# A change to a kernel

A Trainium2 kernel in Tile for eight cores. Each change is traced through the code before it is run; then its result is given, and at the end why.

## The inputs

From the reference program:

~~~python
kernel_name = 'mk_adj_preln_d2_adj_1024_4aee23'
def setup_float32(seed: int = 0):
    np.random.seed(seed)
    _w = jnp.asarray
    def _rec_inputs():
        import jax
        import jax.numpy as jnp
        _gk = jax.random.key(0)
        x = -0.0003929 + 0.9999 * jax.random.normal(jax.random.fold_in(_gk, 1), (32, 512, 1024), jnp.float32)
        _a = jax.random.bernoulli(jax.random.fold_in(_gk, 2), 0.015625, (512, 512))
        _a = jnp.logical_or(_a, jnp.swapaxes(_a, -1, -2))
        _a = jnp.logical_or(_a, jnp.eye(512, dtype=bool))
        _af = _a.astype(jnp.float32)
        _af = _af * jax.random.uniform(jax.random.fold_in(_gk, 3), (512, 512), jnp.float32, 0.05, 0.198159)
        adj = _af
        return x, adj
    x, adj = _rec_inputs()
    def _L0_gnn_setup():
        import jax, jax.numpy as jnp
        import numpy as np
        NEG_SLOPE = 0.01
        key = jax.random.key(0)
        k1, k2, k3, k4, k5 = jax.random.split(key, 5)
        B, C, N, O = (32, 512, 1024, 512)
        x = jax.random.normal(k1, (B, C, N), dtype=jnp.float32)
        wq = jax.random.normal(k2, (C,), dtype=jnp.float32) * (1.0 / np.sqrt(C))
        wk = jax.random.normal(k3, (C,), dtype=jnp.float32) * (1.0 / np.sqrt(C))
        wm = jax.random.normal(k4, (O, C), dtype=jnp.float32) * (1.0 / np.sqrt(C))
        bm = jax.random.normal(k5, (O,), dtype=jnp.float32) * 0.01
        return {'x': x, 'wq': wq, 'wk': wk, 'wm': wm, 'bm': bm}
    _L0_gnn_all = _L0_gnn_setup()
    _L0_gnn_in = {k: v for k, v in _L0_gnn_all.items() if k in ('wq', 'wk', 'bm', )}
    del _L0_gnn_all
    def _L1_gnn_setup():
        import jax, jax.numpy as jnp
        import numpy as np
        DIM = 199
        K_HOP = 3
        def _khop_support(n, k):
            A = np.eye(n, dtype=np.float64)
            idx = np.arange(n)
            A[idx, (idx + 1) % n] = 1.0
            A[(idx + 1) % n, idx] = 1.0
            S = np.linalg.matrix_power(A, k)
            return (S > 0).astype(np.float32)
        key = jax.random.key(0)
        kx, kk = jax.random.split(key)
        batch, n, f = (256, DIM, 1024)
        x = jax.random.normal(kx, (batch, n, f), dtype=jnp.float32)
        support = jnp.asarray(_khop_support(n, K_HOP))
        limit = float(np.sqrt(6.0 / (n + n)))
        kernel = jax.random.uniform(kk, (n, n), minval=-limit, maxval=limit, dtype=jnp.float32)
        bias = jnp.zeros((f,), dtype=jnp.float32)
        return {'x': x, 'support': support, 'kernel': kernel, 'bias': bias}
    _L1_gnn_all = _L1_gnn_setup()
    _L1_gnn_in = {k: v for k, v in _L1_gnn_all.items() if k in ('bias', )}
    del _L1_gnn_all
    return {
        "x": x,
        "adj": adj,
        "L0_gnn_wq": _L0_gnn_in["wq"],
        "L0_gnn_wk": _L0_gnn_in["wk"],
        "L0_gnn_bm": _L0_gnn_in["bm"],
        "L1_gnn_bias": _L1_gnn_in["bias"],
    }
def setup_inputs():
    return {k: jnp.asarray(v).astype(jnp.bfloat16) for k, v in setup_float32(0).items()}
~~~

## The kernel

This version passes the check below.

~~~python
import concourse.bass as bass
from concourse import mybir
from concourse.libnrt import get_dma_mask_from_physical, logical_to_physical_core_id, PhysicalAddress
from concourse.masks import make_identity
BF = mybir.dt.bfloat16
F32 = mybir.dt.float32
AF = mybir.ActivationFunctionType
ALU = mybir.AluOpType
AX = mybir.AxisListType
NB = 4
C = 512
N = 1024
P = 128
KC = C // P
NJ = N // P
HB = 512
EPS = 1e-5
WARM = (8, 4)
FULL = slice(0, N)
PRM = {
    "E1": [[0, 1, 1, 0, 0, 0, 0, 0], [0, 1, 1, 0, 0, 0, 1, 0], [1, 0, 1, 1, 1, 0, 1, 0], [1, 1, 1, 0, 1, 0, 1, 1]],
    "E2": [[1, 1, 0, 0, 1, 1, 0, 1], [0, 0, 1, 0, 1, 0, 0, 0], [1, 1, 0, 1, 0, 1, 0, 1], [1, 1, 0, 1, 1, 0, 1, 0]],
    "UVD": [[0, 0, 1, 0], [0, 1, 0, 1], [1, 0, 0, 0], [0, 0, 0, 1]],
    "HD": [[0, 0, 0, 0], [0, 1, 0, 1], [0, 1, 0, 0], [1, 1, 0, 0]],
    "RA": [[1, 0, 1, 0], [1, 1, 0, 1], [1, 0, 0, 0], [0, 0, 0, 0]],
    "GD": [[1, 0, 0, 0], [0, 0, 0, 0], [0, 0, 0, 0], [0, 0, 0, 0]],
    "T": [49.4, 73.6, 88.3, 131.9],
    "chain": [-78.9, 43.4, 60.8, 76.0],
    "ln1": [[-30.9, -62.8, -55.8, -47.2], [-16.2, 2.6, -15.0, -14.0], [112.3, 25.3, 109.0, 137.0], [200.9, 190.5, 124.3, 176.4]],
    "E": [-70.4, 84.7, 102.6, 59.0],
    "Estep": [7.7, 1.7, 4.9, 4.9],
    "G": [[-3.9, -52.0, 7.0, 22.0], [-49.4, 15.3, 9.2, -0.1], [27.7, 71.2, 80.4, 18.3], [226.3, 231.6, 181.7, 215.5]],
    "psq": [-53.4, -28.7, 77.7, 98.9],
    "l1": [49.3, 81.1, 103.0, 200.6],
    "y": [38.3, -5.9, -68.8, -73.8],
    "ao": [19.3, -31.6, -47.8, -81.7],
    "bias": [115.6, 123.7, -63.0, 15.9],
    "z": [-64.9, -14.1, 3.0, 39.4],
    "W": [15.9, 76.9],
    "enter": -99.0,
    "l1x": 146.0,
    "lo": [[2.1 * c + .5 * (m if c < 3 else (m + 1) % 4) for m in range(4)] for c in range(4)],
    "enters": [36.0, 86.0],
    "TA": [1, 1],
}
def input_shard_spec():
    return {"x": (("core_a", "core_b", "hbm"), None, None)}
def _rank0(arm):
    base = arm.logical - arm.logical % 8
    phys = logical_to_physical_core_id(base, arm.node_id_4, trn_type="TRN2")
    pa = PhysicalAddress.from_phys(phys, node_id=arm.node_id_4)
    return pa, get_dma_mask_from_physical(arm.pa.phys, phys)
def _incs(arm):
    res = {}
    for r in range(1, 8):
        ph = logical_to_physical_core_id(arm.logical + r, arm.node_id_4, trn_type="TRN2")
        res[r] = bin(get_dma_mask_from_physical(ph, arm.pa.phys)).count("1")
    return res
LAT = {"PE": 0.19, "DVE": 0.14, "ACT": 0.14, "POOL": 0.09, "X": 0.0, "N": 0.0}
SAME = {"PE": 0.0, "DVE": 0.13, "ACT": 0.12, "POOL": 0.1, "X": 0.0, "N": 0.0}
class Plan:
    def __init__(self):
        self.ops = []
        self.w = {}
        self.r = {}
    def add(self, eng, dur, due, reads, writes, fn, at=0.0):
        i = len(self.ops)
        deps = set()
        for k in reads:
            if k in self.w:
                deps.add(self.w[k])
        for k in writes:
            if k in self.w:
                deps.add(self.w[k])
            deps.update(self.r.get(k, ()))
        for k in reads:
            self.r.setdefault(k, set()).add(i)
        for k in writes:
            self.w[k] = i
            self.r[k] = set()
        deps.discard(i)
        self.ops.append((eng, dur, due, deps, fn, at, writes))
    def order(self):
        n = len(self.ops)
        users = [[] for _ in range(n)]
        left = [0] * n
        for i, o in enumerate(self.ops):
            left[i] = len(o[3])
            for d in o[3]:
                users[d].append(i)
        ready = {e: {} for e in LAT}
        free = {e: 0.0 for e in LAT}
        start, end = [0.0] * n, [0.0] * n
        def release(i):
            eng, _, _, deps, _, at, _ = self.ops[i]
            t = at
            for d in deps:
                de = self.ops[d][0]
                t = max(t, end[d] + (SAME[eng] if de == eng else LAT[de]))
            ready[eng][i] = t
        for i in range(n):
            if not left[i]:
                release(i)
        out = []
        while True:
            best = None
            for e, q in ready.items():
                if not q:
                    continue
                t = max(free[e], min(q.values()))
                if best is None or t < best[0]:
                    best = (t, e)
            if best is None:
                break
            t, e = best
            q = ready[e]
            i = min((k for k, v in q.items() if v <= t + 1e-9), key=lambda k: (self.ops[k][2], k))
            del q[i]
            start[i] = t
            end[i] = t + self.ops[i][1]
            free[e] = end[i]
            out.append(i)
            for u in users[i]:
                left[u] -= 1
                if not left[u]:
                    release(u)
        assert len(out) == n
        return sorted(out, key=lambda k: (start[k], k)), start, end
class Env:
    pass
def build(v):
    nc = v.nc
    pl = Plan()
    add = pl.add
    def T(b):
        return PRM["T"][b]
    add("X", 0, 0, [], ["adj"], None, 3.2)
    for b in range(NB):
        for c in range(KC):
            add("X", 0, 0, [], [("x", b, c)], None, (1.65, 4.0, 4.8, 5.6)[c] if b == 0 else 7.05 + .8 * (4 * b - 4 + c))
    add("DVE", .1, 0, [], ["warm"], lambda: nc.vector.memset(v.warm[:], 0.0))
    add("DVE", .1, 0, [], ["sel0"], lambda: nc.vector.memset(v.sel[:], 0.0))
    add("DVE", .01, 0, [], ["nhalf"], lambda: nc.vector.memset(v.nhalf[:], -0.5))
    add("DVE", .01, 0, [], ["ones1"], lambda: nc.vector.memset(v.ones1[:], 1.0))
    add("DVE", .05, 0, [], ["onesb"], lambda: nc.vector.memset(v.onesb[:], 1.0))
    add("DVE", .14, 1, [], ["D"], lambda: nc.vector.memset(v.D[:], 0.0))
    add("DVE", .14, 1, [], ["Dz"], lambda: nc.vector.memset(v.Dz[:], 0.0))
    add("DVE", .1, 0, [], ["onesf"], lambda: nc.vector.memset(v.onesf[:], 1.0))
    add("POOL", .4, 0, [], ["ident"], lambda: make_identity(nc, v.ident[:]))
    add("POOL", 1.95, 0, ["sel0"], ["sel"], lambda: nc.gpsimd.affine_select(
        out=v.sel[:], in_=v.sel[:], compare_op=ALU.not_equal, fill=1.0, base=0,
        pattern=[[-1, 2 * NJ], [0, P]], channel_multiplier=1))
    add("POOL", .5, 0, [], ["identf"], lambda: make_identity(nc, v.identf[:]))
    add("DVE", .07, T(0) + 5, [], ["bm"], lambda: nc.vector.tensor_copy(v.bm[:], v.bm16[:]), 6.0)
    add("POOL", 4.0, PRM["W"][1], ["adj"], ["W"], lambda: nc.gpsimd.tensor_tensor(v.W[:], v.adj_sb[:], v.adj_sb[:], op=ALU.mult), PRM["W"][0])
    def warm_up(n, due, reads):
        def f():
            for i in range(n):
                nc.tensor.matmul(v.uc[:, 0:C], v.warm[:, 0:P], v.warm[:], start=i == 0, stop=i == n - 1)
        add("PE", .33 * n, due, ["warm"] + reads, ["uc"], f)
    warm_up(WARM[0], 0, [])
    def transposes():
        for c in range(KC):
            for o in range(KC):
                nc.tensor.transpose(v.pt()[:, c, o * P:(o + 1) * P], v.adj_sb[:, o, c * P:(c + 1) * P], v.ident[:])
    add("PE", .9, 3, ["adj", "ident"], ["A0"], transposes)
    warm_up(WARM[1], 6, ["A0"])
    for g in range(2):
        eng = nc and (nc.scalar.copy if PRM["TA"][g] else nc.vector.tensor_copy)
        add("ACT" if PRM["TA"][g] else "DVE", .9 if PRM["TA"][g] else .6, 4, ["A0"], [("adjT", g)],
            lambda g=g, eng=eng: eng(v.adjT[:, 2 * g:2 * g + 2, :], v.pt()[:, 2 * g:2 * g + 2, :]))
    def ln_scal(key, due, mv, ve, rstd, nmr, st):
        add("DVE", .08, due, [(key, "st", 0), (key, "st", 1)], [(key, "mv")], lambda: nc.vector.bn_aggr(mv, st))
        add("POOL", .175, due, [(key, "mv")], [(key, "ve")], lambda: nc.gpsimd.tensor_scalar(ve, mv[:, 1:2], EPS, None, op0=ALU.add))
        add("POOL", .505, due, [(key, "ve"), "nhalf"], [(key, "rstd")], lambda: nc.gpsimd.tensor_tensor(rstd, ve, v.nhalf[:], op=ALU.pow))
        add("POOL", .235, due, [(key, "mv"), (key, "rstd")], [(key, "nmr")],
            lambda: nc.gpsimd.tensor_scalar(nmr, mv[:, 0:1], rstd, -1.0, op0=ALU.mult, op1=ALU.mult))
    def ln_smalls(key):
        w = v.lnw[:, v.nln(), :]
        return w[:, 12:14], w[:, 14:15], w[:, 15:16], w[:, 16:17], w[:, 0:12].rearrange("p (a b) -> p a b", a=2)
    def normed(key, due, src, dst, rk, wk, rstd, nmr, on_dve):
        r = [rk, (key, "rstd"), (key, "nmr")]
        if on_dve:
            add("DVE", .46, due, r, [(key, "n")], lambda: nc.vector.tensor_scalar(dst, src, rstd, nmr, op0=ALU.mult, op1=ALU.add))
            add("DVE", .34, due, [(key, "n")], [wk], lambda: nc.vector.tensor_scalar(dst, dst, 0.0, None, op0=ALU.max))
        else:
            add("ACT", 1.135, due, r, [wk], lambda: nc.scalar.activation(dst, src, AF.Relu, bias=nmr, scale=rstd))
    def ln1(b, c, due, on_dve=False):
        key = ("ln1", b, c)
        mv, ve, rstd, nmr, st = ln_smalls(key)
        x, h = v.x[b], v.h[b % 2]
        for s in range(2):
            add("DVE", .603, due, [("x", b, c)], [(key, "st", s)], lambda s=s: nc.vector.bn_stats(st[:, s, :], x[:, c, s * HB:(s + 1) * HB]))
        ln_scal(key, due, mv, ve, rstd, nmr, st)
        normed(key, due, x[:, c, :], h[:, c, :], ("x", b, c), ("h", b % 2, c), rstd, nmr, on_dve)
    def psq(b, c, due):
        h = v.h[b % 2]
        def f():
            for j in range(NJ):
                nc.tensor.matmul(v.uc[:, 2 * j:2 * j + 2], h[:, c, j * P:(j + 1) * P], v.wqk[:, :, c],
                                 start=c == 0 and j == 0, stop=c == KC - 1 and j == NJ - 1, skip_group_check=True)
        add("PE", .24, due, [("h", b % 2, c)], ["uc", ("psq", b, c)], f)
    def bcast(D, q0, rk, dst, s, slot, wk, due, on_dve=False):
        pu = v.uc if slot == "uc" else v.uz
        add("PE", .269, due, [rk, "onesb"], [slot],
            lambda: nc.tensor.matmul(pu[:], v.onesb[:], D[:, q0 + 4 * s:q0 + 4 * s + 4, :], start=True, stop=True))
        if on_dve:
            add("DVE", .6, due, [slot], [wk], lambda: nc.vector.tensor_copy(dst[:, s * HB:(s + 1) * HB], pu[:]))
        else:
            add("ACT", .48, due, [slot], [wk], lambda: nc.scalar.copy(dst[:, s * HB:(s + 1) * HB], pu[:]))
    def spread(nr, src, D, rk, wk, due):
        add("DVE", .07 + .53 * nr / 8, due, [rk, "sel"], [wk], lambda: nc.vector.tensor_tensor(
            D[0:nr, 0:nr, :], v.sel[0:nr, 0:nr, :], src.unsqueeze(1).to_broadcast([nr, nr, P]), op=ALU.mult))
    def chain(b, due):
        w = v.chw[:, b, :]
        qk = w[:, 0:16].rearrange("p (j t) -> p j t", t=2)
        m1, qm, t2m, uv, dq, AC = w[:, 16:17], w[:, 17:18], w[:, 18:34], w[:, 34:50], w[:, 50:58], w[:, 58:74].rearrange("p (t j) -> p t j", t=2)
        mx, uvT = v.mx[b], v.uvT[b]
        K = ("ch", b)
        add("DVE", .08, due, ["uc"], [(K, "qk")], lambda: nc.vector.tensor_copy(qk, v.uc[:, 0:16].rearrange("p (j t) -> p j t", t=2)))
        add("DVE", .08, due, [(K, "qk")], [(K, "m1")], lambda: nc.vector.tensor_reduce(m1, qk[:, :, 0], axis=AX.X, op=ALU.max))
        add("PE", .13, due, [(K, "m1"), "identf"], ["uc"], lambda: nc.tensor.transpose(v.uc[0:1, 0:P], m1, v.identf[:]))
        add("DVE", .2, due, ["uc"], [(K, "mx")], lambda: nc.vector.tensor_reduce(mx[:], v.uc[0:1, 0:P], axis=AX.X, op=ALU.max))
        add("PE", .16, due, [(K, "mx"), "onesf"], ["uc"], lambda: nc.tensor.matmul(v.uc[:, 0:1], v.onesf[:], mx[:], start=True, stop=True))
        add("DVE", .07, due, ["uc"], [(K, "qm")], lambda: nc.vector.tensor_copy(qm, v.uc[:, 0:1]))
        add("DVE", .135, due, [(K, "qm"), (K, "qk")], [(K, "ta")], lambda: nc.vector.tensor_scalar(t2m[:, 0:NJ], qk[:, :, 1], qm, 0.0, op0=ALU.add, op1=ALU.min))
        add("DVE", .135, due, [(K, "qm"), (K, "qk")], [(K, "tb")], lambda: nc.vector.tensor_scalar(t2m[:, NJ:], qk[:, :, 1], qm, 0.0, op0=ALU.add, op1=ALU.max))
        add("DVE", .135, due, [(K, "qm"), (K, "qk")], [(K, "dq")], lambda: nc.vector.tensor_scalar(dq, qk[:, :, 0], qm, None, op0=ALU.subtract))
        add("ACT", .1, due, [(K, "ta")], [(K, "u")], lambda: nc.scalar.activation(uv[:, 0:NJ], t2m[:, 0:NJ], AF.Exp, scale=0.99))
        add("ACT", .1, due, [(K, "tb")], [(K, "v")], lambda: nc.scalar.activation(uv[:, NJ:], t2m[:, NJ:], AF.Exp, scale=-0.99))
        add("ACT", .1, due + .01, [(K, "dq")], [("C", b)], lambda: nc.scalar.activation(AC[:, 1, :], dq, AF.Exp, scale=0.01))
        add("ACT", .1, due + .01, [(K, "dq")], [("A", b)], lambda: nc.scalar.activation(AC[:, 0, :], dq, AF.Exp, scale=1.0))
        add("PE", .13, due, [(K, "u"), (K, "v"), "identf"], ["uc"], lambda: nc.tensor.transpose(v.uc[0:2 * NJ, 0:P], uv, v.identf[:]))
        add("DVE", .2, due, ["uc"], [(K, "uvT")], lambda: nc.vector.tensor_copy(uvT[:], v.uc[0:2 * NJ, 0:P]))
        spread(2 * NJ, uvT[:], v.D, (K, "uvT"), "D", due)
        for i in (1, 0):
            for s in range(2):
                bcast(v.D, i * NJ, "D", v.UV[b % 2][i], s, "uz" if b == 0 and s == 1 else "uc", ("UV", b % 2, i, s), due + .02,
                      on_dve=PRM["UVD"][b][(1 - i) * 2 + s])
        v.AC[b] = AC
    def e_chunk(b, j, due):
        AC, (U, V), E = v.AC[b], v.UV[b % 2], v.E[b % 2]
        i = v.ne()
        t1, t2 = v.t1[i % 3], v.t2[i % 3]
        rv = [("UV", b % 2, 1, 0), ("UV", b % 2, 1, 1), ("C", b)]
        ru = [("UV", b % 2, 0, 0), ("UV", b % 2, 0, 1), ("A", b)]
        if PRM["E1"][b][j]:
            add("ACT", 1.04, due, rv, [("t1", i % 3)], lambda: nc.scalar.activation(t1[:], V[:], AF.Copy, scale=AC[:, 1, j:j + 1]))
        else:
            add("DVE", .395, due, rv, [("t1", i % 3)], lambda: nc.vector.tensor_scalar(t1[:], V[:], AC[:, 1, j:j + 1], None, op0=ALU.mult))
        if PRM["E2"][b][j]:
            add("ACT", 1.04, due, ru, [("t2", i % 3)], lambda: nc.scalar.activation(t2[:], U[:], AF.Copy, scale=AC[:, 0, j:j + 1]))
        else:
            add("DVE", .395, due, ru, [("t2", i % 3)], lambda: nc.vector.tensor_scalar(t2[:], U[:], AC[:, 0, j:j + 1], None, op0=ALU.mult))
        add("DVE", .603, due, [("t1", i % 3), ("t2", i % 3)], [("E", b % 2, j)], lambda: nc.vector.tensor_tensor(E[:, j, :], t1[:], t2[:], op=ALU.max))
    def g_mm(b, jj, slot, due, i, c):
        h = v.h[b % 2]
        add("PE", .269, due, [("h", b % 2, c), ("adjT", c // 2)], [(slot, "w"), slot] if (i, c) == (0, 0) else [(slot, "w")],
            lambda: nc.tensor.matmul(v.big(slot)[:, i * C:(i + 1) * C], h[:, c, (2 * jj + i) * P:(2 * jj + i + 1) * P], v.adjT[:, c, :], start=c == 0, stop=c == KC - 1))
    def g_out(b, jj, slot, due):
        GT = v.GT[b % 2]
        dve = PRM["GD"][b][jj]
        add("DVE" if dve else "ACT", 1.135 if dve else .905, due, [(slot, "w"), slot], [("GT", b % 2, jj)],
            lambda: (nc.vector.tensor_copy if dve else nc.scalar.copy)(GT[:, 2 * jj:2 * jj + 2, :], v.big(slot)[:].rearrange("p (a b) -> p a b", a=2)))
    def g_slice(b, jj, slot, due):
        for i in range(2):
            for c in range(KC):
                g_mm(b, jj, slot, due, i, c)
        g_out(b, jj, slot, due)
    def agg(b):
        GT, E, x, psz = v.GT[b % 2], v.E[b % 2], v.x[b], v.uz
        t0 = T(b)
        last = b == NB - 1
        zinv = v.zinv[b % 2]
        zT = v.zT[b]
        def z_mm(j):
            for m in range(NJ):
                nc.tensor.matmul(psz[:, m:m + 1], E[:, j, m * P:(m + 1) * P], v.ones1[:],
                                 start=j == 0 and m == 0, stop=j == NJ - 1 and m == NJ - 1, skip_group_check=True)
        for j in range(NJ):
            add("PE", .16, t0 - 1 + PRM["z"][b] + .1 * j, [("E", b % 2, j), "ones1"], ["uz"], lambda j=j: z_mm(j))
        zc = v.chw[:, b, 74:82]
        add("DVE", .11, t0, ["uz"], [("zc", b)], lambda: nc.vector.reciprocal(zc, v.uz[:, 0:NJ]))
        add("PE", .13, t0, [("zc", b), "identf"], ["uz"], lambda: nc.tensor.transpose(v.uz[0:NJ, 0:P], zc, v.identf[:]))
        add("DVE", .2, t0, ["uz"], [("zT", b)], lambda: nc.vector.tensor_copy(zT[:], v.uz[0:NJ, 0:P]))
        spread(NJ, zT[:], v.Dz, ("zT", b), "Dz", t0)
        for s in range(2):
            bcast(v.Dz, 0, "Dz", zinv, s, "uc" if last and s else "uz", ("zinv", b % 2, s), t0)
        for o in range(KC):
            slot = ("A0", "A1")[o % 2]
            if last:
                slot = ("A0", "A1", "B", "u")[o]
            split = o == KC - 1
            order = [(j, s) for s in range(2) for j in range(NJ)] if split else [(j, s) for j in range(NJ) for s in range(2)]
            for i, (j, s) in enumerate(order):
                due = t0 + 4.2 * o + .26 * i
                def dst(s, slot=slot):
                    if slot == "u":
                        return (v.uc, v.uz)[s][:]
                    return v.big(slot)[:, s * HB:(s + 1) * HB]
                def f(o=o, j=j, s=s, dst=dst):
                    nc.tensor.matmul(dst(s), GT[:, j, o * P:(o + 1) * P], E[:, j, s * HB:(s + 1) * HB], start=j == 0, stop=j == NJ - 1)
                sk = ("uc", "uz")[s] if slot == "u" else slot
                w = [(sk, "w")] if i else [(sk, "w"), sk]
                if slot == "u" and j == 0:
                    w = [(sk, "w"), sk]
                add("PE", .269, due, [("GT", b % 2, j // 2), ("E", b % 2, j)], w, f)
            due = t0 + 4.2 * (o + 1) + PRM["ao"][b]
            t, x1, h2 = v.t[v.nt() % 2], v.x1[o], v.h2[b % 2]
            tk, xk = ("t", id(t)), ("x1", o)
            key = ("ln2", b, o)
            mv, ve, rstd, nmr, st = ln_smalls(key)
            hs = [slice(0, HB), slice(HB, N)] if split else [slice(0, N)]
            for hi, sl in enumerate(hs):
                tks = [(tk, hi)] if split else [(tk, 0), (tk, 1)]
                if slot == "u":
                    src, r = (v.uc, v.uz)[hi], [("uc", "uz")[hi], (("uc", "uz")[hi], "w")]
                    srcf = lambda src=src: src[:]
                else:
                    r = [slot, (slot, "w")]
                    srcf = lambda slot=slot, sl=sl: v.big(slot)[:, sl]
                add("DVE", .6 if split else 1.135, due, r + [("zinv", b % 2, 0), ("zinv", b % 2, 1)], tks,
                    lambda sl=sl, srcf=srcf, t=t: nc.vector.tensor_tensor(t[:, sl], srcf(), zinv[:, sl], op=ALU.mult))
                if PRM["RA"][b][o] and not split:
                    add("ACT", 1.135, due, ["bm"], tks,
                        lambda sl=sl, o=o, t=t: nc.scalar.activation(t[:, sl], t[:, sl], AF.Relu, bias=v.bm[:, o:o + 1], scale=1.0))
                else:
                    add("DVE", .27 if split else .4, due, ["bm"], tks,
                        lambda sl=sl, o=o, t=t: nc.vector.tensor_scalar(t[:, sl], t[:, sl], v.bm[:, o:o + 1], 0.0, op0=ALU.add, op1=ALU.max))
                add("DVE", .34 if split else .603, due, tks + [("x", b, o)], [(xk, hi)],
                    lambda sl=sl, o=o, t=t, x1=x1: nc.vector.tensor_tensor(x1[:, sl], x[:, o, sl], t[:, sl], op=ALU.add))
                for s in range(2):
                    if sl.start <= s * HB < sl.stop:
                        add("DVE", .603, due, [(xk, hi)], [(key, "st", s)],
                            lambda s=s, x1=x1, st=st: nc.vector.bn_stats(st[:, s, :], x1[:, s * HB:(s + 1) * HB]))
            ln_scal(key, due, mv, ve, rstd, nmr, st)
            xks = [(xk, i) for i in range(len(hs))]
            r = xks + [(key, "rstd"), (key, "nmr")]
            add("ACT", 1.135, due, r, [("h2", b % 2, o)],
                lambda o=o, x1=x1, rstd=rstd, nmr=nmr: nc.scalar.activation(h2[:, o, :], x1[:], AF.Relu, bias=nmr, scale=rstd))
            def bias(o=o, x1=x1, xks=xks):
                e = nc.vector if last and o == KC - 1 else nc.gpsimd
                add("DVE" if last and o == KC - 1 else "POOL", .603 if last and o == KC - 1 else 2.07, t0 + 4.2 * o + PRM["bias"][b],
                    xks + ["bias"] + [(("ln2", b, q), "nmr") for q in range(o + 2) if q < KC], [("x", b, o)],
                    lambda: e.tensor_tensor(x[:, o, :], x1[:], v.bias[:], op=ALU.add))
            if o:
                pending()
            pending = bias
        pending()
    def ymap(b, m):
        return KC if (b, m) == (NB - 2, KC - 1) else m
    v.ymap = ymap
    def l1_mm(b, dst, m, c, s, due, reads, writes):
        add("PE", .269, due, [("h2", b % 2, c), "W"] + reads, writes,
            lambda: nc.tensor.matmul(dst(), v.W[:, c, m * P:(m + 1) * P], v.h2[b % 2][:, c, s * HB:(s + 1) * HB], start=c == 0, stop=c == KC - 1))
    def l1(b, ms=range(KC)):
        t0 = PRM["l1"][b]
        x = v.x[b]
        if b < NB - 1:
            for m in ms:
                slot = ("A0", "A1")[m % 2]
                if ymap(b, m) == KC:
                    slot, t0 = "A0", PRM["l1x"] - 2.1 * m
                for c in range(KC):
                    for s in range(2):
                        l1_mm(b, lambda slot=slot, s=s: v.big(slot)[:, s * HB:(s + 1) * HB], m, c, s, t0 + 2.1 * m + .5 * c, [],
                              [(slot, "w"), slot] if (c, s) == (0, 0) else [(slot, "w")])
                y = v.y[ymap(b, m)]
                add("DVE", 1.135, t0 + 2.1 * m + PRM["y"][b], [slot, (slot, "w"), ("x", b, m)], [("y", ymap(b, m))],
                    lambda slot=slot, m=m, y=y: nc.vector.tensor_tensor(y[:], v.big(slot)[:], x[:, m, :], op=ALU.add))
            return
        slots = ("A0", "A1", "B")
        for c in range(KC):
            for m in (3, 0, 1, 2) if c == KC - 1 else range(KC):
                for s in range(2):
                    if m < 3:
                        sk, d = slots[m], lambda m=m, s=s: v.big(slots[m])[:, s * HB:(s + 1) * HB]
                    else:
                        sk, d = ("uc", "uz")[s], lambda s=s: (v.uc, v.uz)[s][:]
                    first = c == 0 and (s == 0 or m == 3)
                    l1_mm(b, d, m, c, s, t0 + PRM["lo"][c][m], [], [(sk, "w"), sk] if first else [(sk, "w")])
                if c == KC - 1:
                    due = t0 + PRM["y"][b] + (0 if m == 3 else m + 1)
                    y = v.y[m]
                    if m < 3:
                        add("DVE", 1.135, due, [sk, (sk, "w"), ("x", b, m)], [("y", m)],
                            lambda m=m, y=y: nc.vector.tensor_tensor(y[:], v.big(slots[m])[:], x[:, m, :], op=ALU.add))
                    else:
                        for s in range(2):
                            sk = ("uc", "uz")[s]
                            add("DVE", .6, due, [sk, (sk, "w"), ("x", b, m)], [("y", m)],
                                lambda m=m, y=y, s=s: nc.vector.tensor_tensor(y[:, s * HB:(s + 1) * HB], (v.uc, v.uz)[s][:], x[:, m, s * HB:(s + 1) * HB], op=ALU.add))
    for c in range(KC):
        ln1(0, c, PRM["ln1"][0][c], PRM["HD"][0][c])
    slots0 = ("B", "A0", "A1")
    for c in range(KC):
        for jj in range(3):
            for i in range(2):
                g_mm(0, jj, slots0[jj], 8 + 1.6 * c, i, c)
        psq(0, c, PRM["psq"][0])
    for jj in range(3):
        g_out(0, jj, slots0[jj], PRM["G"][0][jj])
    chain(0, PRM["chain"][0])
    for c in range(KC):
        ln1(1, c, PRM["ln1"][1][c], PRM["HD"][1][c])
    g_slice(0, 3, "B", PRM["G"][0][3])
    for j in range(NJ):
        e_chunk(0, j, PRM["E"][0] + PRM["Estep"][0] * j)
    for jj in range(4):
        g_slice(1, jj, ("A0", "A1", "B", "A0")[jj], PRM["G"][1][jj])
    for c in range(KC):
        psq(1, c, PRM["psq"][1] + 2 * c)
    add("POOL", .3, 0, [], ["send", "adj"], lambda: v.enter(0), PRM["enters"][0])
    def sends(b, m):
        add("POOL", .7, -99, [("y", ymap(b, m))], ["send"], lambda: v.send(b, m))
        add("N", 4.7, 0, [], ["send"], None)
    for b in range(NB):
        nb = b + 1
        if nb < NB:
            chain(nb, PRM["chain"][nb])
        if b + 2 < NB:
            for c in range(KC):
                ln1(b + 2, c, PRM["ln1"][b + 2][c], PRM["HD"][b + 2][c])
        agg(b)
        if nb < NB:
            for j in range(NJ):
                e_chunk(nb, j, PRM["E"][nb] + PRM["Estep"][nb] * j)
        if b + 2 < NB:
            for jj in range(4):
                g_slice(b + 2, jj, "B", PRM["G"][b + 2][jj])
            for c in range(KC):
                psq(b + 2, c, PRM["psq"][b + 2])
        if b == NB - 1:
            l1(b - 1, [KC - 1])
            sends(b - 1, KC - 1)
        l1(b, range(KC - 1) if b == NB - 2 else range(KC))
        if b == NB - 2:
            add("POOL", .3, PRM["enter"], [], ["send"] + [("E", 0, j) for j in range(NJ)] + [("GT", 0, jj) for jj in range(4)] +
                [("h", i, c) for i in range(2) for c in range(KC)] + [("x", i, c) for i in range(2) for c in range(KC)] +
                [(k, i) for k in ("t1", "t2") for i in range(3)] + [("UV", p, i, q) for p in range(2) for i in range(2) for q in range(2)] +
                [("adjT", 0), ("adjT", 1), "adj"], lambda: v.enter_late())
        if b < NB - 1:
            for m in range(KC - 1 if b == NB - 2 else KC):
                sends(b, m)
        else:
            add("POOL", .7, T(b) + 33, [("y", m) for m in range(KC)], ["send"], lambda b=b: v.send(b))
        if b == 0:
            add("POOL", .3, 0, [], ["send"] + [("x", 0, c) for c in range(KC)], lambda: v.enter(1), PRM["enters"][1])
    return pl
def kernel(tc, ins, outs):
    nc = tc.nc
    x, adj = ins["x"], ins["adj"]
    wq_d, wk_d, bm_d, bias_d = ins["L0_gnn_wq"], ins["L0_gnn_wk"], ins["L0_gnn_bm"], ins["L1_gnn_bias"]
    out = outs[0]
    out_v = out.rearrange("(r b) (m p) n -> b m p r n", r=8, b=NB, m=KC)
    NBD = NB - 2
    stage = [nc.dram_tensor(f"stg{s}", [P, 7, N], BF) for s in range(6)]
    groups = [list(range(8))]
    POOL_SP = [mybir.EngineType.Pool, mybir.EngineType.SP]
    with (
        tc.tile_pool(name="const", bufs=1) as cp,
        tc.tile_pool(name="psum", bufs=1, space=bass.MemoryType.PSUM) as pp,
    ):
        v = Env()
        v.nc = nc
        def sb(name, shape, dt=BF):
            return cp.tile(list(shape), dt, name=name)
        v.x = [sb(f"x{b}", [P, KC, N]) for b in range(NB)]
        v.adj_sb, v.adjT, v.W = sb("adj_sb", [P, KC, C]), sb("adjT", [P, KC, C]), sb("W", [P, KC, C])
        v.wqk, v.bm16, v.bias = sb("wqk", [P, 2, KC]), sb("bm16", [P, KC]), sb("bias", [P, N])
        v.bm = sb("bm", [P, KC], F32)
        v.ident, v.identf = sb("ident", [P, P]), sb("identf", [P, P], F32)
        v.ones1, v.onesf, v.nhalf = sb("ones1", [P, 1]), sb("onesf", [1, P], F32), sb("nhalf", [P, 1], F32)
        v.sel, v.warm = sb("sel", [2 * NJ, 2 * NJ, P]), sb("warm", [P, C])
        v.onesb, v.D, v.Dz = sb("onesb", [P, P]), sb("D", [P, 2 * NJ, P]), sb("Dz", [P, NJ, P])
        v.lnw, v.chw = sb("lnw", [P, 2 * NB * KC, 17], F32), sb("chw", [P, NB, 82], F32)
        v.mx = [sb(f"mx{b}", [1, 1], F32) for b in range(NB)]
        v.uvT = [sb(f"uvT{b}", [2 * NJ, P]) for b in range(NB)]
        v.zT = [sb(f"zT{b}", [NJ, P]) for b in range(NB)]
        v.UV = [[sb(f"UV{b}{i}", [P, N]) for i in range(2)] for b in range(2)]
        v.zinv = [sb(f"zinv{b}", [P, N]) for b in range(2)]
        v.h = [sb(f"h{b}", [P, KC, N]) for b in range(2)]
        v.GT = [sb(f"GT{b}", [P, NJ, C]) for b in range(2)]
        v.E = [sb(f"E{b}", [P, NJ, N]) for b in range(2)]
        v.t = [sb(f"t{i}", [P, N]) for i in range(2)]
        v.t1 = [sb(f"ta{i}", [P, N]) for i in range(3)]
        v.t2 = [sb(f"tb{i}", [P, N]) for i in range(3)]
        v.x1 = [sb(f"x1{i}", [P, N]) for i in range(KC)]
        v.y = [sb(f"y{i}", [P, N]) for i in range(KC + 1)]
        v.h2 = [sb(f"h2{i}", [P, KC, N]) for i in range(2)]
        lz, lz2 = sb("lz", [P, KC, N]), sb("lz2", [P, KC, N])
        v.AC = {}
        cnt = {}
        def counter(k):
            def f():
                cnt[k] = cnt.get(k, -1) + 1
                return cnt[k]
            return f
        v.nln, v.ne, v.nt = counter("ln"), counter("e"), counter("t")
        v.uc = pp.tile([P, HB], F32, name="uc")
        v.uz = pp.tile([P, HB], F32, name="uz")
        lazy = {}
        def big(slot):
            if slot not in lazy:
                lazy[slot] = pp.tile([P, N], F32, name=slot, tag="T" + slot)
            return lazy[slot]
        def pt():
            if "pt" not in lazy:
                lazy["pt"] = pp.tile([P, KC, C], BF, name="pt", tag="TA0")
            return lazy["pt"]
        v.big, v.pt = big, pt
        def load_x(b, c):
            nc.sync.dma_start(out=v.x[b][:, c, :], in_=x[b, c * P:(c + 1) * P, :])
        for c in range(KC):
            load_x(0, c)
            if c == 0:
                nc.sync.dma_start(out=v.adj_sb[:], in_=adj.rearrange("(k p) m -> p k m", p=P))
        nc.sync.dma_start(out=v.wqk[:, 0, :], in_=wq_d.rearrange("(k p) -> p k", p=P))
        nc.sync.dma_start(out=v.wqk[:, 1, :], in_=wk_d.rearrange("(k p) -> p k", p=P))
        nc.sync.dma_start(out=v.bm16[:], in_=bm_d.rearrange("(k p) -> p k", p=P))
        for b in range(1, NB):
            for c in range(KC):
                load_x(b, c)
        nc.sync.dma_start(out=v.bias[:], in_=bias_d.rearrange("(o n) -> o n", o=1).broadcast_to([P, N]))
        le, lx0, lx1, lh0 = v.E[0], v.x[0], v.x[1], v.h[0]
        lg = v.GT[0][:].rearrange("p (a b) c -> p a (b c)", a=KC)
        allr = tuple(range(1, 8))
        half = [w[:].rearrange("p (a b) c -> p a (b c)", a=2) for w in (v.adj_sb, v.adjT)]
        first = [
            [((1, 2, 3, 4), lz[:]), ((5, 6, 7), lz2[:, 0:3, :])],
            [((1,), lz2[:, 3:4, :]), ((2, 3), half[0]), ((4, 5, 6, 7), stage[0][:, 3:7, :])],
            [(allr, stage[1][:])],
            [(allr, stage[2][:])],
        ]
        second = [
            [((1, 2, 3, 4), lz[:]), ((5, 6, 7), lz2[:, 0:3, :])],
            [((1, 2, 3, 4), lx0[:]), ((5,), lz2[:, 3:4, :]), ((6, 7), half[0])],
            [(allr, stage[3][:])],
            [(allr, stage[4][:])],
        ]
        outs01 = [[w[:] for w in stage[:3]] + [lz[:], lz2[:], v.adj_sb[:]],
                  [w[:] for w in stage[3:5]] + [lz[:], lz2[:], lx0[:], v.adj_sb[:]]]
        early = [
            [((r,), stage[5][:, r - 1:r, :]) for r in range(1, 8)],
            [((1, 2, 3, 4), le[:, 0:4, :]), ((5, 6, 7), le[:, 4:7, :])],
            [((1, 2, 3, 4), lx0[:]), ((5, 6, 7), lx1[:, 0:3, :])],
            [((r,), lg[:, r - 1:r, :]) for r in range(1, 5)] + [((r,), lh0[:, r - 5:r - 4, :]) for r in range(5, 8)],
        ]
        one = [w[:].rearrange("p (a n) -> p a n", a=1) for w in v.t1 + v.t2 + v.UV[0] + v.UV[1]]
        slots = [w[:, i:i + 1, :] for w in (lz, lz2, v.h[1]) for i in range(KC)]
        slots += [le[:, 7:8, :], lx1[:, 3:4, :], lh0[:, 3:4, :]] + one + [w[:, i:i + 1, :] for w in half for i in range(2)]
        early = [(m, FULL, row) for m, row in enumerate(early)]
        late = [(m, sl, [((r,), slots[7 * m + r - 1][:, :, sl]) for r in range(1, 8)])
                for m, sl in ((3, slice(0, HB)), (3, slice(HB, N)), (0, FULL), (1, FULL), (2, FULL))]
        land_all = [stage[5][:], le[:], lx0[:], lx1[:], v.GT[0][:], lh0[:], v.h[1][:], lz[:], lz2[:], v.adj_sb[:], v.adjT[:]]
        land_all += [w[:] for w in v.t1 + v.t2 + v.UV[0] + v.UV[1]]
        queue = []
        def due(b, m):
            if b == NB - 2:
                return queue[:3] if m == 2 else queue[3:] if m == 3 else []
            return queue[:1] if m == 2 else queue[1:] if m == 3 else []
        def send_in(cc, b, pieces, sync):
            if pieces[0][0] == 0:
                queue.clear()
            queue.extend(pieces)
            for arm in tc.SwitchCoreId(POOL_SP, n=256):
                rank = arm.logical % 8
                if rank == 0:
                    inc = _incs(arm)
                    first = b < NB - 1 and pieces[0][0] == 0
                    if first:
                        cc.wait_entry_barrier(synchronizes=sync)
                    def own(m, sl):
                        nc.sync.dma_start(out=out_v[b, m, :, 0, sl], in_=v.y[v.ymap(b, m)][:, sl])
                    def theirs(m, sl, run):
                        rs, ap, sem = run
                        cc.wait_inc(sem, sum(inc[r] for r in rs), acquire=[ap])
                        nc.sync.dma_start(out=out_v[b, m, :, rs[0]:rs[-1] + 1, sl], in_=ap)
                    if b < NB - 1:
                        (m, sl, runs), = pieces
                        own(m, sl)
                        for m, sl, runs in due(b, m):
                            for run in runs:
                                theirs(m, sl, run)
                        continue
                    own(*pieces[0][:2])
                    for i, (m, sl, runs) in enumerate(pieces):
                        nxt = [1, 2] if not i else [i + 1] if 1 < i < len(pieces) - 1 else []
                        for k, run in enumerate(runs):
                            if k == 2:
                                for q in nxt:
                                    own(*pieces[q][:2])
                            theirs(m, sl, run)
                else:
                    pa0, mask = _rank0(arm)
                    for m, sl, runs in pieces:
                        for rs, ap, sem in runs:
                            if rank in rs:
                                cc.remote_dma(ap[:, rank - rs[0], :], v.y[v.ymap(b, m)][:, sl], remote_sem=sem, pid=pa0.pnc, routing_id=pa0.rid, dma_engine_mask=mask)
        st = {}
        def enter(b):
            rows = (first, second)[b]
            st["cm"] = tc.collective(replica_groups=groups, shared_outs=outs01[b], sems=sum(len(r) for r in rows), stream=f"sa{b}")
            st["cc"] = st["cm"].__enter__()
            st["sems"] = iter(st["cc"].sems)
        v.enter = enter
        def send(b, m=None):
            if b < NBD:
                rows = (first, second)[b]
                send_in(st["cc"], b, [(m, FULL, [(rs, ap, next(st["sems"])) for rs, ap in rows[m]])], outs01[b])
                if m == KC - 1:
                    st["cm"].__exit__(None, None, None)
                return
            cc, it = st["cc"], st["sems"]
            send_in(cc, b, [(m, sl, [(rs, ap, next(it)) for rs, ap in row]) for m, sl, row in (early[m:m + 1] if b == NBD else late)], land_all)
            if b == NB - 1:
                st["cm"].__exit__(None, None, None)
        def enter_late():
            st["cm"] = tc.collective(replica_groups=groups, shared_outs=land_all, sems=sum(len(r[2]) for r in early + late), stream="sb")
            st["cc"] = st["cm"].__enter__()
            st["sems"] = iter(st["cc"].sems)
        v.enter_late = enter_late
        v.send = send
        pl = build(v)
        order, _, _ = pl.order()
        ET = mybir.EngineType
        with tc.manual_schedule(engines={ET.PE, ET.Pool, ET.DVE, ET.Activation}):
            for i in order:
                fn = pl.ops[i][4]
                if fn is not None:
                    fn()
~~~

## The check

Each version is built for the chip and then run in the instruction-level simulator with its race detector on. The run must end, and the outputs must be finite and agree with the reference within bounds. A version can fail by a data race, a semaphore race, a deadlock, NaN or inf, wrong values, a read of memory that it has not written, or a refusal by the build. The simulator fills memory that was never written with NaN and refuses most reads of bytes that still belong to an earlier tile. Tile gives a tile its slot at its first write; tiles of one tag take their slots in the order in which the code first writes them, while other ready work may be reordered; a deadlock over slots is found when the kernel is built.

## Change 1, to the kernel above

~~~diff
--- before.py
+++ after.py
@@ -435,7 +435,7 @@
             sends(b - 1, KC - 1)
         l1(b, range(KC - 1) if b == NB - 2 else range(KC))
         if b == NB - 2:
-            add("POOL", .3, PRM["enter"], [], ["send"] + [("E", 0, j) for j in range(NJ)] + [("GT", 0, jj) for jj in range(4)] +
+            add("POOL", .3, PRM["enter"], [], ["send"] + [("E", 0, j) for j in range(NJ)] + ["D"] + [("zinv", 0, s) for s in range(2)] + [("h2", 1, c) for c in range(KC)] + [("GT", 0, jj) for jj in range(4)] +
                 [("h", i, c) for i in range(2) for c in range(KC)] + [("x", i, c) for i in range(2) for c in range(KC)] +
                 [(k, i) for k in ("t1", "t2") for i in range(3)] + [("UV", p, i, q) for p in range(2) for i in range(2) for q in range(2)] +
                 [("adjT", 0), ("adjT", 1), "adj"], lambda: v.enter_late())
@@ -454,7 +454,7 @@
     out = outs[0]
     out_v = out.rearrange("(r b) (m p) n -> b m p r n", r=8, b=NB, m=KC)
     NBD = NB - 2
-    stage = [nc.dram_tensor(f"stg{s}", [P, 7, N], BF) for s in range(6)]
+    stage = [nc.dram_tensor(f"stg{s}", [P, 7, N], BF) for s in range(5)]
     groups = [list(range(8))]
     POOL_SP = [mybir.EngineType.Pool, mybir.EngineType.SP]
     with (
@@ -540,19 +540,22 @@
         ]
         outs01 = [[w[:] for w in stage[:3]] + [lz[:], lz2[:], v.adj_sb[:]],
                   [w[:] for w in stage[3:5]] + [lz[:], lz2[:], lx0[:], v.adj_sb[:]]]
+        lD = [v.D[:, NJ * i:NJ * i + NJ, :].rearrange("p a b -> p (a b)").rearrange("p (a n) -> p a n", a=1) for i in range(2)]
+        zi = v.zinv[0][:].rearrange("p (a n) -> p a n", a=1)
         early = [
-            [((r,), stage[5][:, r - 1:r, :]) for r in range(1, 8)],
+            [((r + 1,), ap) for r, ap in enumerate([v.h2[1][:, i:i + 1, :] for i in range(KC)] + [zi] + lD)],
             [((1, 2, 3, 4), le[:, 0:4, :]), ((5, 6, 7), le[:, 4:7, :])],
             [((1, 2, 3, 4), lx0[:]), ((5, 6, 7), lx1[:, 0:3, :])],
             [((r,), lg[:, r - 1:r, :]) for r in range(1, 5)] + [((r,), lh0[:, r - 5:r - 4, :]) for r in range(5, 8)],
         ]
+        land_all = [v.h2[1][:], v.zinv[0][:], v.D[:]]
         one = [w[:].rearrange("p (a n) -> p a n", a=1) for w in v.t1 + v.t2 + v.UV[0] + v.UV[1]]
         slots = [w[:, i:i + 1, :] for w in (lz, lz2, v.h[1]) for i in range(KC)]
         slots += [le[:, 7:8, :], lx1[:, 3:4, :], lh0[:, 3:4, :]] + one + [w[:, i:i + 1, :] for w in half for i in range(2)]
         early = [(m, FULL, row) for m, row in enumerate(early)]
         late = [(m, sl, [((r,), slots[7 * m + r - 1][:, :, sl]) for r in range(1, 8)])
                 for m, sl in ((3, slice(0, HB)), (3, slice(HB, N)), (0, FULL), (1, FULL), (2, FULL))]
-        land_all = [stage[5][:], le[:], lx0[:], lx1[:], v.GT[0][:], lh0[:], v.h[1][:], lz[:], lz2[:], v.adj_sb[:], v.adjT[:]]
+        land_all += [ le[:], lx0[:], lx1[:], v.GT[0][:], lh0[:], v.h[1][:], lz[:], lz2[:], v.adj_sb[:], v.adjT[:]]
         land_all += [w[:] for w in v.t1 + v.t2 + v.UV[0] + v.UV[1]]
         queue = []
         def due(b, m):
~~~

### Trace

1. Hunks in order.
 - `enter_late` op: its write list gains `"D"`, `("zinv", 0, s)` for s 0..1 and `("h2", 1, c)` for c 0..3.
 - `stage`: six DRAM tensors become five.
 - `lD`, `zi`: new views of `v.D` (two halves) and `v.zinv[0]`.
 - `early[0]`: the seven landings for batch 2, m=0 move from `stage[5]` to `h2[1]` rows 0..3, `zi` and `lD`.
 - `land_all`: starts with `h2[1]`, `zinv[0]`, `D`; `stage[5]` leaves.

2. Names and indices. `stage[:3]`, `stage[3:5]`, `first` and `second` use indices 0..4, so range(5) covers them. Both uses of `stage[5]` are gone. `land_all` is assigned before both `+=` lines.

3. Shapes. The list has 4+1+2 = 7 entries, and `enumerate` with `r + 1` gives ranks 1..7. `v.D` is [128,16,128]; a half is 8*128 = 1024 columns, viewed as [128,1,1024]. `ap[:, rank - rs[0], :]` uses index 0 each time. The semaphore count for that row was 7 and stays 7. No SBUF tile is added.

4. Is `D` dead after entry? `spread(2 * NJ, uvT[:], v.D, ...)` and the `bcast(v.D, ...)` reads occur only in `chain`. The last is chain(3), added at b=2 before the enter op, with reads under key "D". Enter writes "D", so it follows those reads; agg(3) uses `Dz`. This landing is closed.

5. Is `zinv[0]` dead? `zinv = v.zinv[b % 2]`: agg(2) uses index 0 and agg(3) index 1. Enter waits for the `("zinv", 0, s)` readers of agg(2), and nothing touches it afterwards.

6. Is `h2[1]` dead? `h2 = v.h2[b % 2]`: batch 1 uses index 1, then batch 3 uses it again. Enter is behind the l1(1) reads through the new key. But agg(3) writes `h2[:, o, :]` with b=3, so index 1, after enter; and l1(3) reads it. So this landing zone is live during the collective, unlike `le`, `lx0`, `lx1`, `lg` and `lh0`, which batch 3 does not use.

7. What orders the landing and its drain against those writes? At `send(2, 0)` ranks 1..4 issue `cc.remote_dma` into rank 0's `h2[1]` rows 0..3. Rank 0 drains late: `return queue[:3] if m == 2`, so the `theirs` reads of m=0 are emitted at `send(2, 2)`. The plan op for a send reads `("y", ...)` and writes "send"; it has no `("h2", 1, c)` key. The plan therefore orders agg(3)'s ACT writes after enter only, not after `send(2, 2)`.

8. Could slots force the order anyway? For o=0, slot A0 is shared with l1(2) m=2, so its matmuls follow y(2,2). For o=1, A1 is free after y(2,1). For o=2 the last batch uses "B", which l1(2) never touches; its prior plan user is g_slice(3). Thus o=2 can start in a PE gap as soon as E and GT of batch 3 are ready.

9. Timing. Sends are spaced by `add("N", 4.7, ...)` plus .7, so `send(2, 2)` comes at least about 10.8 after `send(2, 0)`. The evacuation due of agg(3) o=2 is 131.9+12.6-81.7 = 62.8, ahead of most work. Its activation into `h2[1]` row 2 can be emitted soon after enter, likely before `send(2, 2)`. o=1 is likely close as well.

10. Consequence. On rank 0, ACT writes row 2 with no wait on rank 3's remote DMA into the same bytes; the remote side waits only on the entry. l1(3) reads that row too. An acquire emitted later cannot order an earlier local write. If every ACT write happened to be emitted after the drain, Tile's WAR tracking would save it, but no key forces that.

11. Does the moved entry deadlock? Enter gains only predecessors added before it in the plan, so no cycle arises there.

12. Ranking: `D`, `zinv[0]`, shapes and semaphores close. The live `h2[1]` landing does not: remote writes and local ACT writes or PE reads of the same SBUF bytes are unordered. The race detector should meet this before any value comparison; wrong values are the second possibility.

Verdict before the run: it fails with a data race (chance of passing: 20 in 100).

### Result

The version passed the check.

## Why change 1 passed

A near version was refused by the build:

~~~text
ValueError: Not enough space for pool "const" with 220.1875 kb per partition, max_allocated=0 in MemoryType.SB. There was 207.8740234375 kb per partition left
Pool allocated at kernel.py:521
~~~

From that version to this one:

~~~diff
--- before.py
+++ after.py
@@ -436,5 +436,5 @@
         l1(b, range(KC - 1) if b == NB - 2 else range(KC))
         if b == NB - 2:
-            add("POOL", .3, PRM["enter"], [], ["send"] + [("E", 0, j) for j in range(NJ)] + [("GT", 0, jj) for jj in range(4)] +
+            add("POOL", .3, PRM["enter"], [], ["send"] + [("E", 0, j) for j in range(NJ)] + ["D"] + [("zinv", 0, s) for s in range(2)] + [("h2", 1, c) for c in range(KC)] + [("GT", 0, jj) for jj in range(4)] +
                 [("h", i, c) for i in range(2) for c in range(KC)] + [("x", i, c) for i in range(2) for c in range(KC)] +
                 [(k, i) for k in ("t1", "t2") for i in range(3)] + [("UV", p, i, q) for p in range(2) for i in range(2) for q in range(2)] +
@@ -489,5 +489,5 @@
         v.y = [sb(f"y{i}", [P, N]) for i in range(KC + 1)]
         v.h2 = [sb(f"h2{i}", [P, KC, N]) for i in range(2)]
-        lz, lz2, lz3 = sb("lz", [P, KC, N]), sb("lz2", [P, KC, N]), sb("lz3", [P, 7, N])
+        lz, lz2 = sb("lz", [P, KC, N]), sb("lz2", [P, KC, N])
         v.AC = {}
         cnt = {}
@@ -541,10 +541,13 @@
         outs01 = [[w[:] for w in stage[:3]] + [lz[:], lz2[:], v.adj_sb[:]],
                   [w[:] for w in stage[3:5]] + [lz[:], lz2[:], lx0[:], v.adj_sb[:]]]
+        lD = [v.D[:, NJ * i:NJ * i + NJ, :].rearrange("p a b -> p (a b)").rearrange("p (a n) -> p a n", a=1) for i in range(2)]
+        zi = v.zinv[0][:].rearrange("p (a n) -> p a n", a=1)
         early = [
-            [((r,), lz3[:, r - 1:r, :]) for r in range(1, 8)],
+            [((r + 1,), ap) for r, ap in enumerate([v.h2[1][:, i:i + 1, :] for i in range(KC)] + [zi] + lD)],
             [((1, 2, 3, 4), le[:, 0:4, :]), ((5, 6, 7), le[:, 4:7, :])],
             [((1, 2, 3, 4), lx0[:]), ((5, 6, 7), lx1[:, 0:3, :])],
             [((r,), lg[:, r - 1:r, :]) for r in range(1, 5)] + [((r,), lh0[:, r - 5:r - 4, :]) for r in range(5, 8)],
         ]
+        land_all = [v.h2[1][:], v.zinv[0][:], v.D[:]]
         one = [w[:].rearrange("p (a n) -> p a n", a=1) for w in v.t1 + v.t2 + v.UV[0] + v.UV[1]]
         slots = [w[:, i:i + 1, :] for w in (lz, lz2, v.h[1]) for i in range(KC)]
@@ -553,5 +556,5 @@
         late = [(m, sl, [((r,), slots[7 * m + r - 1][:, :, sl]) for r in range(1, 8)])
                 for m, sl in ((3, slice(0, HB)), (3, slice(HB, N)), (0, FULL), (1, FULL), (2, FULL))]
-        land_all = [lz3[:], le[:], lx0[:], lx1[:], v.GT[0][:], lh0[:], v.h[1][:], lz[:], lz2[:], v.adj_sb[:], v.adjT[:]]
+        land_all += [ le[:], lx0[:], lx1[:], v.GT[0][:], lh0[:], v.h[1][:], lz[:], lz2[:], v.adj_sb[:], v.adjT[:]]
         land_all += [w[:] for w in v.t1 + v.t2 + v.UV[0] + v.UV[1]]
         queue = []
~~~

The riskiest place is `h2[1]`: rank 0 receives batch 2, m=0 of ranks 1 to 4 there, and `agg(3)` later rewrites it, since `v.h2[b % 2]` is index 1 again. On the front side, the new `("h2", 1, c)` keys put entry after `l1(1)`'s reads. On the back side, `theirs` announces the count through `cc.wait_inc` with `acquire=[ap]`. That call executes nothing, but rank 0's later reads and writes of that buffer wait for the count, and Tile's WAR tracking holds the writes behind the output DMA. That protects only writes emitted after `send(2, 2)`.

The plan favours that order without forcing it. o=0 shares A0 with `l1(2)` m=2, so it follows y(2,2). o=2 takes the same `v.t` tile as o=0, and o=3 the same as o=1. o=1 follows y(2,1) and still needs 16 matmuls, evacuation and the ln2 steps. The emitted order is not printed; the pass supports it.

After entry only the landings and their drain touch `D` and `zinv[0]`.

In the near version, `lz3`, `[P, 7, N]` bf16, is 7*1024*2 = 14,336 bytes, 14 KiB per partition. 220.1875 - 14 = 206.1875, below 207.874. Reusing dead or idle tiles removes exactly that.

On a chip. No chip run of this version is shown, and a pass in the simulator leaves that open.

The trace in hindsight. The forecast was wrong. Step 9 fails: step 8's "o=2 can start in a PE gap" holds for its matmuls, but step 9 carried it over to its activation. The evacuation writes `v.t[v.nt() % 2]`. Four counts per batch give batch 3 t[0], t[1], t[0], t[1], so `("t", id(t))` holds o=2 behind o=0's add, and slot A0 holds o=0 behind y(2,2). The due of 62.8 is only a priority, not a start.

Step 9's "o=1 is likely close as well" was never added up. From the printed durations, 16*.269 = 4.3, then 1.135, .4, .603, two .603 and about 1 for the scalars come after y(2,1), against about 10.8 from `send(2, 0)` to `send(2, 2)`. The sum is about 8.6 without the latencies and counts from y(2,1), while 10.8 is a least spacing that counts from `send(2, 0)`, so these figures alone do not settle the order of o=1.

Step 10 named the right condition, then treated it as unmet; step 12 called the accesses unordered on that basis. Steps 1 to 8 and 11 stand; step 8 is true of the PSUM slots but left out the scratch tiles.

To carry over. When a landing buffer is live again later, follow every tile key on the way to its next writer (scratch tiles as well as PSUM slots) before saying that the write can be emitted ahead of the acquire.
